# A change to a kernel

A Trainium2 kernel in raw Bass. Each change is traced through the code before it is run; then its result is given, and at the end why.

## The inputs

From the reference program:

~~~python
kernel_name = 'mk_seq_postln_d1_jaxref_r4_5dc73c'
_drawn_inputs = setup_inputs
def setup_inputs(seed: int=0):
    np.random.seed(seed)
    _w = jnp.asarray
    def _L0_attn_setup():
        import jax, jax.numpy as jnp
        import numpy as np
        B, L, D = (8, 1024, 256)
        key = jax.random.key(seed)
        k1, k2, k3, k4, k5 = jax.random.split(key, 5)
        s = 1.0 / np.sqrt(D)
        return {'x': jax.random.normal(k1, (B, L, D), dtype=jnp.float32), 'Wg': jax.random.uniform(k2, (1, D), dtype=jnp.float32, minval=-s, maxval=s), 'bg': jax.random.uniform(k3, (1,), dtype=jnp.float32, minval=-s, maxval=s), 'Wout': jax.random.uniform(k4, (D, D), dtype=jnp.float32, minval=-s, maxval=s), 'bout': jax.random.uniform(k5, (D,), dtype=jnp.float32, minval=-s, maxval=s)}
    _L0_attn_in = _L0_attn_setup()
    def _L0_ffn_setup():
        import jax, jax.numpy as jnp
        import numpy as np
        DIM = 256
        def _reference_tuple_inner(x, W_r, W_k, W_v, mu_r, mu_k):
            B, T, C = x.shape
            x_prev = jnp.concatenate([jnp.zeros((B, 1, C), x.dtype), x[:, :-1, :]], axis=1)
            xr = mu_r * x + (1.0 - mu_r) * x_prev
            xk = mu_k * x + (1.0 - mu_k) * x_prev
            r = jax.nn.sigmoid(jnp.einsum('btc,dc->btd', xr, W_r))
            k = jnp.einsum('btc,dc->btd', xk, W_k)
            k_act = jnp.square(jax.nn.relu(k))
            out = r * jnp.einsum('btc,dc->btd', k_act, W_v)
            new_state = x[:, -1, :]
            return (out, new_state)
        key = jax.random.key(seed)
        ks = jax.random.split(key, 6)
        B, T, C = (8, 512, DIM)
        x = jax.random.normal(ks[0], (B, T, C), dtype=jnp.float32)
        s = 1.0 / np.sqrt(C)
        W_r = jax.random.uniform(ks[1], (C, C), jnp.float32, -s, s)
        W_k = jax.random.uniform(ks[2], (C, C), jnp.float32, -s, s)
        W_v = jax.random.uniform(ks[3], (C, C), jnp.float32, -s, s)
        mu_r = jax.random.uniform(ks[4], (C,), jnp.float32)
        mu_k = jax.random.uniform(ks[5], (C,), jnp.float32)
        return {'x': x, 'W_r': W_r, 'W_k': W_k, 'W_v': W_v, 'mu_r': mu_r, 'mu_k': mu_k}
    _L0_ffn_in = _L0_ffn_setup()
    _d = {'L0_attn_x': _L0_attn_in['x'], 'L0_attn_Wg': _L0_attn_in['Wg'], 'L0_attn_bg': _L0_attn_in['bg'], 'L0_attn_Wout': _L0_attn_in['Wout'], 'L0_attn_bout': _L0_attn_in['bout'], 'L0_ffn_W_r': _L0_ffn_in['W_r'], 'L0_ffn_W_k': _L0_ffn_in['W_k'], 'L0_ffn_W_v': _L0_ffn_in['W_v'], 'L0_ffn_mu_r': _L0_ffn_in['mu_r'], 'L0_ffn_mu_k': _L0_ffn_in['mu_k']}
    _x0 = _d['L0_attn_x']
    _d['L0_attn_x'] = jax.random.normal(jax.random.fold_in(jax.random.key(seed), 1), (2, 2048, 256), dtype=_x0.dtype)
    del _x0
    return _d
def setup_inputs(seed=0):
    import zlib
    import numpy as np
    out = dict(_drawn_inputs(seed))
    spreads = {}
    factors = {'L0_ffn_W_r': 3.084, 'L0_ffn_mu_r': 6.452}
    for name, (base, spread) in spreads.items():
        noise = np.random.default_rng([zlib.crc32(name.encode()), seed]).standard_normal(out[name].shape)
        drawn = base * np.exp(spread * noise) if base else spread * noise
        out[name] = jnp.asarray(drawn.astype(out[name].dtype))
    for name, factor in factors.items():
        out[name] = (out[name] * factor).astype(out[name].dtype)
    return out
~~~

## The kernel

This version passes the check below. Lines that stand in the diff are not repeated here, as marked.

~~~python
from contextlib import ExitStack
import concourse.bass as bass
from concourse import mybir
P = 128
GROUP = 512
TILES = GROUP // P
# ... lines 7 to 13 stand in the diff
    def after(self, n=1):
        return Step(self.j + (self.b + n) // 2, (self.b + n) % 2)
    def count(self, each=1, part=None):
        return (self.j * 2 + self.b) * each + (each if part is None else part)
def build(nc, x, Wg, bg, WoutT, bout, WrT, WkT, WvT, mus, out):
    B, T, C = x.shape
    HALVES = C // P
    STEPS = B * T // GROUP
    assert B == 2 and C == 2 * P and T % GROUP == 0 and STEPS >= 6
    x_steps = x.rearrange("b (j k p) c -> b j p k c", p=P, k=TILES)
    out_steps = out.rearrange("b (j k p) c -> b j p k c", p=P, k=TILES)
# ... lines 25 to 32 stand in the diff
            return ctx.enter_context(nc.semaphore(name))
        wout = sb("wout", [P, HALVES, C])
        wk = sb("wk", [P, HALVES, C])
# ... lines 36 to 42 stand in the diff
        ident = sb("ident", [P, P])
        minus_half = sb("minus_half", [P, TILES])
        minus_one = sb("minus_one", [P, TILES])
        eps = sb("eps", [P, TILES])
# ... lines 47 to 53 stand in the diff
        hidden = [sb(f"hidden{b}", [P, HALVES, GROUP]) for b in range(2)]
        y_tok = [sb(f"y_tok{b}", [P, TILES, C]) for b in range(2)]
        shifted = [sb(f"shifted{b}", [P, 2, HALVES, GROUP + 1]) for b in range(2)]
        out_tok = [sb(f"out_tok{b}", [P, TILES, C]) for b in range(2)]
        dot_terms = sb("dot_terms", [P, 2, TILES, C])
        z1 = sb("z1", [P, TILES, C])
        z2 = sb("z2", [P, TILES, C])
        stats = sb("stats", [P, 2, TILES, 6])
# ... lines 62 to 69 stand in the diff
        pair_gx_attn = [psum(f"pair_gx_attn{h}", [P, GROUP]) for h in range(2)]
# ... lines 71 to 76 stand in the diff
        s_mu = sem("s_mu")
        s_wk = sem("s_wk")
        s_wr = sem("s_wr")
        s_wv = sem("s_wv")
        s_ident = sem("s_ident")
# ... lines 82 to 96 stand in the diff
        s_mom1 = sem("s_mom1")
        s_ln1 = sem("s_ln1")
        s_y = sem("s_y")
        s_yT = sem("s_yT")
        s_carry = sem("s_carry")
        s_shift = sem("s_shift")
        s_mix_k = sem("s_mix_k")
        s_mix_r = sem("s_mix_r")
# ... lines 105 to 110 stand in the diff
        s_rv = sem("s_rv")
        s_z2 = sem("s_z2")
        s_st2 = sem("s_st2")
        s_mom2 = sem("s_mom2")
# ... lines 115 to 150 stand in the diff
            gp.memset(ident[:, :], 0.0).then_inc(s_const, 1)
            pool.wait_ge(s_const, 1)
            gp.affine_select(out=ident[:, :], in_=ident[:, :], compare_op=ALU.not_equal, fill=1.0, base=0,
                             pattern=[[-1, P]], channel_multiplier=1).then_inc(s_ident, 1)
# ... lines 155 to 169 stand in the diff
                gp.tensor_tensor(norm[:, n, 1, :], moments[:, n, :, 0], minus_one[:, :], ALU.mult).then_inc(s_small, 1)
                pool.wait_ge(s_small, step.count(4, 2))
# ... lines 172 to 227 stand in the diff
                act.wait_ge(s_gate, step.count())
                sc.activation(gate[b][:, 2, :], gate[b][:, 1, :], ACT.Identity, scale=-1.0, bias=1.0).then_inc(s_one_minus, 1)
                for k in range(TILES):
                    last = sc.activation(gated_x[b][:, k, :], x_tok[b][:, k, :], ACT.Copy, scale=gate[b][:, 1, k:k + 1])
                last.then_inc(s_gx, 1)
# ... lines 233 to 245 stand in the diff
                for h in range(HALVES):
                    act.wait_ge(s_yT, step.count(2, h + 1))
                    for n in range(2):
# ... lines 249 to 296 stand in the diff
                last.then_inc(s_dot, 1)
# ... lines 298 to 306 stand in the diff
                                         hidden[b][:, h, GROUP - 1:GROUP], ALU.mult, ALU.add).then_inc(s_scan, 1)
            def tile_stats(n, z, s_ready, s_st, s_mom, step):
                for k in range(TILES):
                    if k % 2 == 0:
                        dve.wait_ge(s_ready, step.count(2, k // 2 + 1))
                    last = v.bn_stats(stats[:, n, k, :], z[:, k, :])
                last.then_inc(s_st, 1)
                dve.wait_ge(s_st, step.count())
                v.tensor_copy(settled_dve[:, :], stats[:, n, 0, 0:1])
# ... lines 316 to 327 stand in the diff
                        dve.wait_ge(s_shift, step.count(2, h + 1))
                        v.scalar_tensor_tensor(out=mixed[:, n, h, :], in0=pair_yT_r[h][:, :], scalar=mu[:, n, h:h + 1],
                                               in1=shifted[step.b][:, n, h, 0:GROUP], op0=ALU.mult,
                                               op1=ALU.add).then_inc(s_mix, 1)
            def gate_v(step):
                for h in range(2):
                    dve.wait_ge(s_v, step.count(2, h + 1))
                    dve.wait_ge(s_sig, step.count(2, h + 1))
                    v.tensor_tensor(pair(rv, h), pair_k_v[h][:, :], pair(r_gate, h), ALU.mult).then_inc(s_rv, 1)
# ... lines 337 to 350 stand in the diff
            dve.wait_ge(s_gate_w, 32)
            gate_dot(Step(0, 0))
# ... lines 353 to 384 stand in the diff
                                           gated_x[b][:, k, h * P:(h + 1) * P], ident[:, :])
                    last.then_inc(s_gx_t, 1)
            def token_product(banks, lhs, w, s_done):
                for h in range(2):
                    for k in (2 * h, 2 * h + 1):
                        for c in range(HALVES):
# ... lines 391 to 402 stand in the diff
                        last = t.transpose(pair_yT_r[h][:, k * P:(k + 1) * P],
                                           y_tok[step.b][:, k, h * P:(h + 1) * P], ident[:, :])
# ... lines 405 to 411 stand in the diff
                        last = t.matmul(pair_k_v[h][:, :], wk[:, c, h * P:(h + 1) * P], mixed[:, 0, c, :],
                                        start=(c == 0), stop=(c == HALVES - 1))
                    last.then_inc(s_k, 1)
            def r_product(step):
# ... lines 416 to 445 stand in the diff
    import concourse.bacc as bacc
    from concourse.bass_utils import run_bass_kernel_spmd
    nc = bacc.Bacc("TRN2", target_bir_lowering=False, num_devices=1)
    arrays = {
        "x": L0_attn_x, "Wg": L0_attn_Wg, "bg": L0_attn_bg, "WoutT": np.transpose(L0_attn_Wout), "bout": L0_attn_bout,
        "WrT": np.transpose(L0_ffn_W_r), "WkT": np.transpose(L0_ffn_W_k), "WvT": np.transpose(L0_ffn_W_v),
        "mus": np.transpose(np.stack([L0_ffn_mu_k, L0_ffn_mu_r]).reshape(2, -1, P), (2, 0, 1)),
    }
    arrays = {n: np.ascontiguousarray(a) for n, a in arrays.items()}
    ins = [nc.dram_tensor(n, a.shape, mybir.dt.from_np(a.dtype), kind="ExternalInput").ap() for n, a in arrays.items()]
    out = nc.dram_tensor("out", arrays["x"].shape, F32, kind="ExternalOutput").ap()
    build(nc, *ins, out)
    ran = run_bass_kernel_spmd(nc, [arrays], core_ids=[0])
    return ran.results[0]["out"]
~~~

## The check

Each version is built for the chip and then run in the instruction-level simulator with its race detector on. The run must end, and the outputs must be finite and agree with the reference within bounds. A version can fail by a data race, a semaphore race, a deadlock, NaN or inf, wrong values, a read of memory that it has not written, or a refusal by the build. The simulator fills memory that was never written with NaN and refuses most reads of bytes that still belong to an earlier tile.

## Change 1, to the kernel above

~~~diff
--- before.py
+++ after.py
@@ -7,7 +7,10 @@
 ALU = mybir.AluOpType
 ACT = mybir.ActivationFunctionType
 F32 = mybir.dt.float32
+F32R = mybir.dt.float32r
 EPS = 1e-5
+LO_ROW = 32
+WARM_UP = 16
 class Step:
     def __init__(self, j, b):
         self.j, self.b = j, b
@@ -25,8 +28,8 @@
     def rows(w):
         return w.rearrange("(h p) n -> p h n", p=P)
     with ExitStack() as ctx:
-        def sb(name, shape):
-            return ctx.enter_context(nc.sbuf_tensor(name, shape, F32))
+        def sb(name, shape, dtype=F32):
+            return ctx.enter_context(nc.sbuf_tensor(name, shape, dtype))
         def psum(name, shape):
             return ctx.enter_context(nc.psum_tensor(name, shape, F32))
         def sem(name):
@@ -36,7 +39,14 @@
         wr = sb("wr", [P, HALVES, C])
         wv = sb("wv", [P, HALVES, C])
         wg_rows = sb("wg_rows", [P, C])
-        bout_rows = sb("bout_rows", [P, 2, C])
+        wout_hi = sb("wout_hi", [P, HALVES, C], F32R)
+        wout_lo = sb("wout_lo", [P, HALVES, C], F32R)
+        wv_hi = sb("wv_hi", [P, HALVES, C], F32R)
+        wv_lo = sb("wv_lo", [P, HALVES, C], F32R)
+        bout_row = sb("bout_row", [P, 2, C])
+        bout_parts = sb("bout_parts", [P, 2, C], F32R)
+        bout_hi = sb("bout_hi", [P, 2, C], F32R)
+        ones = sb("ones", [P, P], F32R)
         bg_col = sb("bg_col", [P, 1])
         mu = sb("mu", [P, 2, HALVES])
         one_minus_mu = sb("one_minus_mu", [P, 2, HALVES])
@@ -47,7 +57,6 @@
         settled_pool = sb("settled_pool", [P, 1])
         settled_dve = sb("settled_dve", [P, 1])
         x_tok = [sb(f"x_tok{b}", [P, TILES, C]) for b in range(2)]
-        x_bias = [sb(f"x_bias{b}", [P, TILES, C]) for b in range(2)]
         gated_x = [sb(f"gated_x{b}", [P, TILES, C]) for b in range(2)]
         gate = [sb(f"gate{b}", [P, 3, TILES]) for b in range(2)]
         decay = [sb(f"decay{b}", [P, GROUP]) for b in range(2)]
@@ -62,8 +71,12 @@
         moments = sb("moments", [P, 2, TILES, 2])
         norm = sb("norm", [P, 2, 4, TILES])
         mixed = sb("mixed", [P, 2, HALVES, GROUP])
+        hidden_hi = sb("hidden_hi", [P, HALVES, GROUP], F32R)
+        hidden_lo = sb("hidden_lo", [P, HALVES, GROUP], F32R)
         relu_k = sb("relu_k", [P, HALVES, GROUP])
         k_act = sb("k_act", [P, HALVES, GROUP])
+        k_hi = sb("k_hi", [P, HALVES, GROUP], F32R)
+        k_lo = sb("k_lo", [P, HALVES, GROUP], F32R)
         r_gate = sb("r_gate", [P, TILES, C])
         rv = sb("rv", [P, TILES, C])
         pair_yT_r = [psum(f"pair_yT_r{h}", [P, GROUP]) for h in range(2)]
@@ -71,6 +84,7 @@
         pair_k_v = [psum(f"pair_k_v{h}", [P, GROUP]) for h in range(2)]
         decay_ps = [psum(f"decay_ps{b}", [P, GROUP]) for b in range(2)]
         s_x = [sem(f"s_x{b}") for b in range(2)]
+        s_x_first = [sem(f"s_x_first{k}") for k in range(TILES)]
         s_gate_w = sem("s_gate_w")
         s_bout = sem("s_bout")
         s_wout = sem("s_wout")
@@ -82,15 +96,23 @@
         s_const = sem("s_const")
         s_zeros = sem("s_zeros")
         s_omm = sem("s_omm")
+        s_bias_zero = sem("s_bias_zero")
+        s_bias_hi = sem("s_bias_hi")
+        s_bias = sem("s_bias")
+        s_wout_hi = sem("s_wout_hi")
+        s_wout_lo = sem("s_wout_lo")
+        s_wv_hi = sem("s_wv_hi")
+        s_wv_lo = sem("s_wv_lo")
         s_dot = sem("s_dot")
         s_gate = sem("s_gate")
         s_one_minus = sem("s_one_minus")
         s_gx = sem("s_gx")
-        s_xb = sem("s_xb")
         s_decay_t = sem("s_decay_t")
         s_gx_t = sem("s_gx_t")
         s_decay = sem("s_decay")
         s_scan = sem("s_scan")
+        s_hidden_hi = sem("s_hidden_hi")
+        s_hidden_lo = sem("s_hidden_lo")
         s_attn = sem("s_attn")
         s_z1 = sem("s_z1")
         s_st1 = sem("s_st1")
@@ -105,6 +127,8 @@
         s_k = sem("s_k")
         s_relu = sem("s_relu")
         s_kact = sem("s_kact")
+        s_k_hi = sem("s_k_hi")
+        s_k_lo = sem("s_k_lo")
         s_r = sem("s_r")
         s_sig = sem("s_sig")
         s_v = sem("s_v")
@@ -115,36 +139,47 @@
         s_ln2 = sem("s_ln2")
         s_out = sem("s_out")
         s_stored = [sem(f"s_stored{b}") for b in range(2)]
+        def starts(step, before):
+            return isinstance(step.j, int) and 2 * step.j + step.b < before
+        def all_steps(engine, body):
+            body(Step(0, 0), STEPS - 1)
+            with engine.Fori(0, STEPS // 2 - 2) as i:
+                body(Step(i, 1), 2)
+                body(Step(i, 1).after(1), 2)
+            for n in range(STEPS - 3, STEPS):
+                body(Step(n // 2, n % 2), STEPS - 1 - n)
+        def flat(t):
+            return t[:, :, :].rearrange("p k c -> p (k c)")
         def pair(t, h):
             return t[:, 2 * h:2 * h + 2, :].rearrange("p k c -> p (k c)")
         block = ctx.enter_context(nc.Block())
         @block.sync
         def _(sp):
             def load(step):
-                if not (isinstance(step.j, int) and step.j == 0):
-                    before = step.after(-2)
-                    sp.wait_ge(s_dot, before.count())
-                    sp.wait_ge(s_gx, before.count())
-                    sp.wait_ge(s_xb, before.count())
+                if not starts(step, 2):
+                    sp.wait_ge(s_dot, step.after(-2).count())
+                    sp.wait_ge(s_gx, step.after(-2).count())
+                    sp.wait_ge(s_z1, step.after(-2).count(2))
                 sp.dma_start(x_tok[step.b][:, :, :], x_steps[step.b, step.j]).then_inc(s_x[step.b], 16)
             def store(step):
                 sp.wait_ge(s_out, step.count())
                 sp.dma_start(out_steps[step.b, step.j], out_tok[step.b][:, :, :]).then_inc(s_stored[step.b], 16)
-            load(Step(0, 0))
+            def body(step, to_come):
+                if to_come >= 2:
+                    load(step.after(2))
+                if not starts(step, 1):
+                    store(step.after(-1))
+            for b in range(2):
+                sp.sem_inc(s_stored[b], 16)
+            for k in range(TILES):
+                sp.dma_start(x_tok[0][:, k, :], x_steps[0, 0][:, k, :]).then_inc(s_x_first[k], 16)
             load(Step(0, 1))
-            sp.dma_start(wout[:, :, :], rows(WoutT)).then_inc(s_wout, 16)
             sp.dma_start(wk[:, :, :], rows(WkT)).then_inc(s_wk, 16)
-            load(Step(1, 0))
-            with sp.Fori(0, STEPS // 2 - 2) as i:
-                for b in range(2):
-                    load(Step(i, b).after(3))
-                    store(Step(i, b))
-            load(Step(STEPS // 2 - 1, 1))
-            for j in (STEPS // 2 - 2, STEPS // 2 - 1):
-                for b in range(2):
-                    store(Step(j, b))
+            sp.dma_start(wv[:, :, :], rows(WvT)).then_inc(s_wv, 16)
+            all_steps(sp, body)
+            store(Step(STEPS // 2 - 1, 1))
             for b in range(2):
-                sp.wait_ge(s_stored[b], 16 * (STEPS // 2))
+                sp.wait_ge(s_stored[b], 16 * (STEPS // 2 + 1))
         @block.gpsimd
         def _(pool):
             gp = nc.gpsimd
@@ -155,15 +190,11 @@
             for tile, value in ((minus_half, -0.5), (minus_one, -1.0), (eps, EPS)):
                 gp.memset(tile[:, :], value).then_inc(s_const, 1)
             pool.wait_ge(s_const, 4)
-            def residual_bias(step):
-                b = step.b
-                pool.wait_ge(s_x[b], (step.j + 1) * 16)
-                if not (isinstance(step.j, int) and step.j == 0):
-                    pool.wait_ge(s_z1, step.after(-2).count(2))
-                for h in range(2):
-                    last = gp.tensor_tensor(pair(x_bias[b], h), pair(x_tok[b], h),
-                                            bout_rows[:, :, :].rearrange("p k c -> p (k c)"), ALU.add)
-                last.then_inc(s_xb, 1)
+            def split_hidden(step):
+                for h in range(HALVES):
+                    pool.wait_ge(s_hidden_hi, step.count(2, h + 1))
+                    gp.tensor_tensor(hidden_lo[:, h, :], hidden[step.b][:, h, :], hidden_hi[:, h, :].bitcast(F32),
+                                     ALU.subtract).then_inc(s_hidden_lo, 1)
             def scale_and_offset(n, s_small, s_moments, step):
                 pool.wait_ge(s_moments, step.count())
                 gp.tensor_tensor(norm[:, n, 0, :], moments[:, n, :, 1], eps[:, :], ALU.add).then_inc(s_small, 1)
@@ -172,56 +203,57 @@
                 gp.tensor_tensor(norm[:, n, 2, :], norm[:, n, 0, :], minus_half[:, :], ALU.pow).then_inc(s_small, 1)
                 pool.wait_ge(s_small, step.count(4, 3))
                 gp.tensor_tensor(norm[:, n, 3, :], norm[:, n, 1, :], norm[:, n, 2, :], ALU.mult).then_inc(s_small, 1)
-                pool.wait_ge(s_small, step.count(4, 4))
-                gp.tensor_tensor(settled_pool[:, :], norm[:, n, 3, 0:1], norm[:, n, 2, 0:1], ALU.mult)
-            def norm1(step):
-                scale_and_offset(0, s_ln1, s_mom1, step)
-                for k in range(TILES):
-                    gp.tensor_scalar(y_tok[step.b][:, k, :], z1[:, k, :], norm[:, 0, 2, k:k + 1],
-                                     norm[:, 0, 3, k:k + 1], ALU.mult, ALU.add).then_inc(s_y, 1)
             def residual2(step):
-                pool.wait_ge(s_out, step.after(-1).count())
+                if not starts(step, 1):
+                    pool.wait_ge(s_out, step.after(-1).count())
                 for h in range(2):
                     pool.wait_ge(s_rv, step.count(2, h + 1))
                     gp.tensor_tensor(pair(z2, h), pair(rv, h), pair(y_tok[step.b], h), ALU.add).then_inc(s_z2, 1)
             def norm2(step):
-                if not (isinstance(step.j, int) and step.j == 0):
-                    pool.wait_ge(s_stored[step.b], step.j * 16)
-                scale_and_offset(1, s_ln2, s_mom2, step)
+                if not starts(step, 2):
+                    pool.wait_ge(s_stored[step.b], step.j * 16 + 16)
+                pool.wait_ge(s_ln2, step.count(4, 4))
+                gp.tensor_tensor(settled_pool[:, :], norm[:, 1, 3, 0:1], norm[:, 1, 2, 0:1], ALU.mult)
                 for k in range(TILES):
                     last = gp.tensor_scalar(out_tok[step.b][:, k, :], z2[:, k, :], norm[:, 1, 2, k:k + 1],
                                             norm[:, 1, 3, k:k + 1], ALU.mult, ALU.add)
                 last.then_inc(s_out, 1)
             def body(step, to_come):
-                if to_come >= 2:
-                    residual_bias(step.after(2))
                 if to_come >= 1:
-                    norm1(step.after(1))
+                    scale_and_offset(0, s_ln1, s_mom1, step.after(1))
+                if to_come >= 2:
+                    split_hidden(step.after(2))
+                if not starts(step, 1):
+                    scale_and_offset(1, s_ln2, s_mom2, step.after(-1))
+                    norm2(step.after(-1))
                 residual2(step)
-                norm2(step)
-            pool.wait_ge(s_bout, 32)
-            residual_bias(Step(0, 0))
-            residual_bias(Step(0, 1))
-            norm1(Step(0, 0))
-            with pool.Fori(0, STEPS // 2 - 1) as i:
-                for b in range(2):
-                    body(Step(i, b), 2)
-            for b in range(2):
-                body(Step(STEPS // 2 - 1, b), 1 - b)
+            pool.wait_ge(s_wout_hi, 1)
+            gp.tensor_tensor(flat(wout_lo), flat(wout), flat(wout_hi).bitcast(F32), ALU.subtract).then_inc(s_wout_lo, 1)
+            split_hidden(Step(0, 0))
+            scale_and_offset(0, s_ln1, s_mom1, Step(0, 0))
+            split_hidden(Step(0, 1))
+            pool.wait_ge(s_wv_hi, 1)
+            gp.tensor_tensor(flat(wv_lo), flat(wv), flat(wv_hi).bitcast(F32), ALU.subtract).then_inc(s_wv_lo, 1)
+            all_steps(pool, body)
+            last_step = Step(STEPS // 2 - 1, 1)
+            scale_and_offset(1, s_ln2, s_mom2, last_step)
+            norm2(last_step)
         @block.scalar
         def _(act):
             sc = nc.scalar
             act.dma_start(wg_rows[:, :], Wg.to_broadcast([P, C])).then_inc(s_gate_w, 16)
             act.dma_start(bg_col[:, :], bg.rearrange("(a n) -> a n", a=1).to_broadcast([P, 1])).then_inc(s_gate_w, 16)
-            for h in range(2):
-                act.dma_start(bout_rows[:, h, :], bout.rearrange("(a n) -> a n", a=1).to_broadcast([P, C])).then_inc(s_bout, 16)
+            act.dma_start(wout[:, :, :], rows(WoutT)).then_inc(s_wout, 16)
+            for row in (0, LO_ROW):
+                for k in range(2):
+                    act.dma_start(bout_row[row:row + 1, k, :], bout.rearrange("(a n) -> a n", a=1)).then_inc(s_bout, 16)
             act.dma_start(mu[:, :, :], mus).then_inc(s_mu, 16)
             act.dma_start(wr[:, :, :], rows(WrT)).then_inc(s_wr, 16)
-            act.dma_start(wv[:, :, :], rows(WvT)).then_inc(s_wv, 16)
+            sc.preload_act_table(ACT.Sigmoid)
             def gate_and_gated_x(step):
                 b = step.b
                 act.wait_ge(s_dot, step.count())
-                if not (isinstance(step.j, int) and step.j == 0):
+                if not starts(step, 2):
                     act.wait_ge(s_decay_t, step.after(-2).count())
                     act.wait_ge(s_gx_t, step.after(-2).count(2))
                 sc.activation(gate[b][:, 1, :], gate[b][:, 0, :], ACT.Sigmoid, bias=bg_col[:, 0:1]).then_inc(s_gate, 1)
@@ -233,13 +265,13 @@
             def copy_decay(step):
                 b = step.b
                 act.wait_ge(s_decay_t, step.count())
-                if not (isinstance(step.j, int) and step.j == 0):
+                if not starts(step, 2):
                     act.wait_ge(s_scan, step.after(-2).count(2))
                 sc.activation(decay[b][:, :], decay_ps[b][:, :], ACT.Copy).then_inc(s_decay, 1)
             def shift(step):
                 b = step.b
                 w = shifted[b]
-                if not (isinstance(step.j, int) and step.j == 0):
+                if not starts(step, 2):
                     act.wait_ge(s_mix_r, step.after(-2).count(2))
                 sc.activation(w[:, :, :, 0:1], w[:, :, :, GROUP:GROUP + 1], ACT.Copy).then_inc(s_carry, 1)
                 act.wait_ge(s_carry, step.count())
@@ -249,48 +281,66 @@
                         last = sc.activation(w[:, n, h, 1:GROUP + 1], pair_yT_r[h][:, :], ACT.Copy,
                                              scale=one_minus_mu[:, n, h:h + 1])
                     last.then_inc(s_shift, 1)
-            def relu_squared(step):
-                for h in range(HALVES):
-                    act.wait_ge(s_k, step.count(2, h + 1))
-                    sc.activation(relu_k[:, h, :], pair_k_v[h][:, :], ACT.Relu).then_inc(s_relu, 1)
-                for h in range(HALVES):
-                    act.wait_ge(s_relu, step.count(2, h + 1))
-                    sc.activation(k_act[:, h, :], relu_k[:, h, :], ACT.Square).then_inc(s_kact, 1)
+            def hidden_high(step):
+                for h in range(HALVES):
+                    act.wait_ge(s_scan, step.count(2, h + 1))
+                    sc.activation(hidden_hi[:, h, :], hidden[step.b][:, h, :], ACT.Copy).then_inc(s_hidden_hi, 1)
+            def norm1(step):
+                act.wait_ge(s_ln1, step.count(4))
+                for k in range(TILES):
+                    sc.activation(y_tok[step.b][:, k, :], z1[:, k, :], ACT.Identity, scale=norm[:, 0, 2, k:k + 1],
+                                  bias=norm[:, 0, 3, k:k + 1]).then_inc(s_y, 1)
+            def relu_squared(step, h):
+                act.wait_ge(s_k, step.count(2, h + 1))
+                sc.activation(relu_k[:, h, :], pair_k_v[h][:, :], ACT.Relu).then_inc(s_relu, 1)
+                act.wait_ge(s_relu, step.count(2, h + 1))
+                sc.activation(k_act[:, h, :], relu_k[:, h, :], ACT.Square).then_inc(s_kact, 1)
+                act.wait_ge(s_kact, step.count(2, h + 1))
+                sc.activation(k_hi[:, h, :], k_act[:, h, :], ACT.Copy).then_inc(s_k_hi, 1)
             def r_sigmoid(step):
                 for h in range(2):
                     act.wait_ge(s_r, step.count(2, h + 1))
                     sc.activation(pair(r_gate, h), pair_yT_r[h][:, :], ACT.Sigmoid).then_inc(s_sig, 1)
             def body(step, to_come):
+                shift(step)
                 if to_come >= 2:
                     gate_and_gated_x(step.after(2))
-                relu_squared(step)
+                relu_squared(step, 0)
+                if to_come >= 2:
+                    copy_decay(step.after(2))
+                relu_squared(step, 1)
+                if to_come >= 2:
+                    hidden_high(step.after(2))
                 r_sigmoid(step)
-                if to_come >= 2:
-                    copy_decay(step.after(2))
                 if to_come >= 1:
-                    shift(step.after(1))
+                    norm1(step.after(1))
             act.wait_ge(s_gate_w, 32)
             gate_and_gated_x(Step(0, 0))
             copy_decay(Step(0, 0))
+            act.wait_ge(s_wout, 16)
+            sc.activation(flat(wout_hi), flat(wout), ACT.Copy).then_inc(s_wout_hi, 1)
             gate_and_gated_x(Step(0, 1))
             copy_decay(Step(0, 1))
+            hidden_high(Step(0, 0))
+            hidden_high(Step(0, 1))
+            act.wait_ge(s_wv, 16)
+            sc.activation(flat(wv_hi), flat(wv), ACT.Copy).then_inc(s_wv_hi, 1)
+            norm1(Step(0, 0))
             act.wait_ge(s_omm, 1)
             act.wait_ge(s_zeros, 4)
-            shift(Step(0, 0))
-            with act.Fori(0, STEPS // 2 - 1) as i:
-                for b in range(2):
-                    body(Step(i, b), 2)
-            for b in range(2):
-                body(Step(STEPS // 2 - 1, b), 1 - b)
+            all_steps(act, body)
         @block.vector
         def _(dve):
             v = nc.vector
             def gate_dot(step):
                 b = step.b
-                dve.wait_ge(s_x[b], (step.j + 1) * 16)
-                if not (isinstance(step.j, int) and step.j == 0):
+                if not starts(step, 1):
+                    dve.wait_ge(s_x[b], (step.j + b) * 16)
+                if not starts(step, 2):
                     dve.wait_ge(s_gate, step.after(-2).count())
                 for k in range(TILES):
+                    if starts(step, 1):
+                        dve.wait_ge(s_x_first[k], 16)
                     last = v.tensor_tensor_reduce(out=dot_terms[:, b, k, :], in0=x_tok[b][:, k, :], in1=wg_rows[:, :],
                                                   scale=1.0, scalar=0.0, op0=ALU.mult, op1=ALU.add,
                                                   accum_out=gate[b][:, 0, k:k + 1])
@@ -298,9 +348,10 @@
             def scan(step):
                 b = step.b
                 dve.wait_ge(s_decay, step.count())
-                if not (isinstance(step.j, int) and step.j == 0):
+                if not starts(step, 2):
                     dve.wait_ge(s_scan, step.after(-2).count(2))
-                    dve.wait_ge(s_attn, step.after(-2).count(2))
+                    dve.wait_ge(s_hidden_hi, step.after(-2).count(2))
+                    dve.wait_ge(s_hidden_lo, step.after(-2).count(2))
                 for h in range(HALVES):
                     dve.wait_ge(s_gx_t, step.count(2, h + 1))
                     v.tensor_tensor_scan(hidden[b][:, h, :], decay[b][:, :], pair_gx_attn[h][:, :],
@@ -316,12 +367,13 @@
                 for k in range(TILES):
                     last = v.bn_aggr(moments[:, n, k, :], stats[:, n, k, :])
                 last.then_inc(s_mom, 1)
-            def residual1(step):
-                dve.wait_ge(s_xb, step.count())
+            def residual1(step, banks=pair_gx_attn):
                 for h in range(2):
                     dve.wait_ge(s_attn, step.count(2, h + 1))
-                    v.tensor_tensor(pair(z1, h), pair_gx_attn[h][:, :], pair(x_bias[step.b], h), ALU.add).then_inc(s_z1, 1)
-                tile_stats(0, z1, s_z1, s_st1, s_mom1, step)
+                    v.tensor_tensor(pair(z1, h), banks[h][:, :], pair(x_tok[step.b], h), ALU.add).then_inc(s_z1, 1)
+            def split_k(step, h):
+                dve.wait_ge(s_k_hi, step.count(2, h + 1))
+                v.tensor_tensor(k_lo[:, h, :], k_act[:, h, :], k_hi[:, h, :].bitcast(F32), ALU.subtract).then_inc(s_k_lo, 1)
             def mix(step):
                 for n, s_mix in ((0, s_mix_k), (1, s_mix_r)):
                     for h in range(HALVES):
@@ -337,14 +389,19 @@
             def body(step, to_come):
                 if to_come >= 2:
                     gate_dot(step.after(2))
+                mix(step)
                 if to_come >= 1:
                     residual1(step.after(1))
+                    tile_stats(0, z1, s_z1, s_st1, s_mom1, step.after(1))
+                split_k(step, 0)
                 if to_come >= 2:
                     scan(step.after(2))
+                split_k(step, 1)
+                if not starts(step, 1):
+                    tile_stats(1, z2, s_z2, s_st2, s_mom2, step.after(-1))
                 gate_v(step)
-                if to_come >= 1:
-                    mix(step.after(1))
-                tile_stats(1, z2, s_z2, s_st2, s_mom2, step)
+            v.memset(flat(bout_parts).bitcast(F32), 0.0).then_inc(s_bias_zero, 1)
+            v.memset(ones[:, :].bitcast(F32), 1.0).then_inc(s_bias_zero, 1)
             for b in range(2):
                 v.memset(hidden[b][:, :, GROUP - 1:GROUP], 0.0).then_inc(s_zeros, 1)
                 v.memset(shifted[b][:, :, :, GROUP:GROUP + 1], 0.0).then_inc(s_zeros, 1)
@@ -353,32 +410,37 @@
             gate_dot(Step(0, 1))
             dve.wait_ge(s_mu, 16)
             v.tensor_scalar(one_minus_mu[:, :, :], mu[:, :, :], -1.0, 1.0, ALU.mult, ALU.add).then_inc(s_omm, 1)
-            dve.wait_ge(s_omm, 1)
+            dve.wait_ge(s_bout, 16 * 4)
+            dve.wait_ge(s_bias_zero, 2)
+            v.tensor_copy(bout_parts[0:1, :, :], bout_row[0:1, :, :]).then_inc(s_bias, 1)
+            v.tensor_copy(bout_hi[LO_ROW:LO_ROW + 1, :, :], bout_row[LO_ROW:LO_ROW + 1, :, :]).then_inc(s_bias_hi, 1)
+            dve.wait_ge(s_bias_hi, 1)
+            v.tensor_tensor(bout_parts[LO_ROW:LO_ROW + 1, :, :], bout_row[LO_ROW:LO_ROW + 1, :, :],
+                            bout_hi[LO_ROW:LO_ROW + 1, :, :].bitcast(F32), ALU.subtract).then_inc(s_bias, 1)
             dve.wait_ge(s_zeros, 4)
             scan(Step(0, 0))
-            residual1(Step(0, 0))
             scan(Step(0, 1))
-            mix(Step(0, 0))
-            with dve.Fori(0, STEPS // 2 - 1) as i:
-                for b in range(2):
-                    body(Step(i, b), 2)
-            for b in range(2):
-                body(Step(STEPS // 2 - 1, b), 1 - b)
+            residual1(Step(0, 0), pair_k_v)
+            tile_stats(0, z1, s_z1, s_st1, s_mom1, Step(0, 0))
+            all_steps(dve, body)
+            tile_stats(1, z2, s_z2, s_st2, s_mom2, Step(STEPS // 2 - 1, 1))
         @block.tensor
         def _(pe):
             t = nc.tensor
             def transpose_gated(step):
                 b = step.b
                 pe.wait_ge(s_one_minus, step.count())
-                if not (isinstance(step.j, int) and step.j == 0):
+                if not starts(step, 2):
                     pe.wait_ge(s_decay, step.after(-2).count())
                 for k in range(TILES):
                     last = t.transpose(decay_ps[b][:, k * P:(k + 1) * P],
                                        gate[b][:, 2, k:k + 1].to_broadcast([P, P]), ident[:, :])
                 last.then_inc(s_decay_t, 1)
                 pe.wait_ge(s_gx, step.count())
-                if not (isinstance(step.j, int) and step.j == 0 and b == 0):
+                if not starts(step, 2):
                     pe.wait_ge(s_z1, step.after(-1).count(2))
+                if not starts(step, 1) and starts(step, 2):
+                    pe.wait_ge(s_scan, 2)
                 for h in range(HALVES):
                     for k in range(TILES):
                         last = t.transpose(pair_gx_attn[h][:, k * P:(k + 1) * P],
@@ -391,12 +453,26 @@
                             last = t.matmul(banks[h][:, (k % 2) * C:(k % 2 + 1) * C], lhs[:, c, k * P:(k + 1) * P],
                                             w[:, c, :], start=(c == 0), stop=(c == HALVES - 1))
                     last.then_inc(s_done, 1)
-            def attn(step):
-                pe.wait_ge(s_scan, step.count(2))
-                token_product(pair_gx_attn, hidden[step.b], wout, s_attn)
+            def split_token_product(banks, x_hi, x_lo, w_hi, w_lo, s_done, bias=False):
+                for h in range(2):
+                    if bias:
+                        t.matmul(banks[h][:, :], ones[:, :], flat(bout_parts), start=True, stop=False)
+                    for k in (2 * h, 2 * h + 1):
+                        columns = banks[h][:, (k % 2) * C:(k % 2 + 1) * C]
+                        for n, (x_part, w_part, c) in enumerate(
+                                [(x, w, c) for c in range(HALVES) for x, w in ((x_lo, w_hi), (x_hi, w_lo), (x_hi, w_hi))]):
+                            final = n == 3 * HALVES - 1
+                            last = t.matmul(columns, x_part[:, c, k * P:(k + 1) * P], w_part[:, c, :],
+                                            start=(n == 0 and not bias), stop=final and (k % 2 == 1 or not bias),
+                                            skip_group_check=bias)
+                    last.then_inc(s_done, 1)
+            def attn(step, banks=pair_gx_attn):
+                pe.wait_ge(s_hidden_hi, step.count(2))
+                pe.wait_ge(s_hidden_lo, step.count(2))
+                split_token_product(banks, hidden_hi, hidden_lo, wout_hi, wout_lo, s_attn, bias=True)
             def transpose_y(step):
                 pe.wait_ge(s_y, step.count(4))
-                if not (isinstance(step.j, int) and step.j == 0 and step.b == 0):
+                if not starts(step, 1):
                     pe.wait_ge(s_sig, step.after(-1).count(2))
                 for h in range(HALVES):
                     for k in range(TILES):
@@ -405,7 +481,7 @@
                     last.then_inc(s_yT, 1)
             def k_product(step):
                 pe.wait_ge(s_mix_k, step.count(2))
-                if not (isinstance(step.j, int) and step.j == 0 and step.b == 0):
+                if not starts(step, 1):
                     pe.wait_ge(s_rv, step.after(-1).count(2))
                 for h in range(HALVES):
                     for c in range(HALVES):
@@ -416,30 +492,32 @@
                 pe.wait_ge(s_mix_r, step.count(2))
                 token_product(pair_yT_r, mixed[:, 1], wr, s_r)
             def v_product(step):
-                pe.wait_ge(s_kact, step.count(2))
-                token_product(pair_k_v, k_act, wv, s_v)
+                pe.wait_ge(s_k_hi, step.count(2))
+                pe.wait_ge(s_k_lo, step.count(2))
+                split_token_product(pair_k_v, k_hi, k_lo, wv_hi, wv_lo, s_v)
             def body(step, to_come):
                 transpose_y(step)
                 if to_come >= 1:
                     attn(step.after(1))
                 k_product(step)
+                if to_come >= 2:
+                    transpose_gated(step.after(2))
                 r_product(step)
-                if to_come >= 2:
-                    transpose_gated(step.after(2))
                 v_product(step)
             pe.wait_ge(s_ident, 1)
+            for _ in range(WARM_UP):
+                t.matmul(pair_k_v[0][:, 0:P], ident[:, :], ident[:, :], start=True, stop=True)
             transpose_gated(Step(0, 0))
-            pe.wait_ge(s_wout, 16)
-            attn(Step(0, 0))
+            pe.wait_ge(s_wout_hi, 1)
+            pe.wait_ge(s_wout_lo, 1)
+            pe.wait_ge(s_bias, 2)
             transpose_gated(Step(0, 1))
+            attn(Step(0, 0), pair_k_v)
             pe.wait_ge(s_wk, 16)
             pe.wait_ge(s_wr, 16)
-            pe.wait_ge(s_wv, 16)
-            with pe.Fori(0, STEPS // 2 - 1) as i:
-                for b in range(2):
-                    body(Step(i, b), 2)
-            for b in range(2):
-                body(Step(STEPS // 2 - 1, b), 1 - b)
+            pe.wait_ge(s_wv_hi, 1)
+            pe.wait_ge(s_wv_lo, 1)
+            all_steps(pe, body)
 def kernel(L0_attn_x, L0_attn_Wg, L0_attn_bg, L0_attn_Wout, L0_attn_bout, L0_ffn_W_r, L0_ffn_W_k, L0_ffn_W_v,
            L0_ffn_mu_r, L0_ffn_mu_k):
     import numpy as np
~~~

### Trace

1. The diff in order:
- Constants: `F32R`, `LO_ROW = 32`, `WARM_UP = 16`; `sb` gains a dtype.
- SBUF: `bout_rows` and `x_bias` go. `wout_hi/lo`, `wv_hi/lo`, `bout_row`, `bout_parts`, `bout_hi`, `ones`, `hidden_hi/lo` and `k_hi/lo` arrive. `hidden_hi` and `hidden_lo` are single, while `hidden` stays double.
- Semaphores: `s_xb` goes. `s_x_first[k]`, bias, weight split, hidden split and k split semaphores arrive.
- `starts`, `all_steps` and `flat` are new; step (0,0) is peeled from the loop.
- sync: first tile in four loads, `s_stored` pre-incremented by 16, new load waits.
- gpsimd: `split_hidden` replaces the residual bias, norm1 moves to scalar, norm2 comes a step later.
- scalar: weight and bias loads, `hidden_high`, `norm1`, `k_hi`, new order.
- vector: bias parts, `residual1` from chosen banks, `split_k`, new order.
- tensor: warm-up into `pair_k_v[0]`, split products, and `transpose_gated(Step(0, 1))` now precedes `attn(Step(0, 0), pair_k_v)`.

2. Loop coverage. `all_steps` runs step 0, then Fori pairs (i,1), (i+1,0) for i = 0..STEPS/2-3, that is, steps 1 to STEPS-4, then STEPS-3 to STEPS-1. With STEPS = 8 (2*2048/512) that is 0; 1..4; 5,6,7, with `to_come` 2,1,0 at the end. Every step occurs once.

3. x arrival. `s_x[0]` no longer counts step 0. `gate_dot` waits for `(step.j + b) * 16`: step (1,0) needs 16, its own load; (0,1) needs 16; (1,1) needs 32. The four `s_x_first` waits cover step 0. The counts agree.

4. Store counts. After the pre-increment, `norm2` at (1,0) waits for `step.j*16+16` = 32, hence one store. Inside the loop at (0,0) the wait is 16, met by `sem_inc`. The first store can only start after `s_out` 1, so it cannot stand in for that increment. The final wait of 16*5 equals 1+4 increments.

5. Bias. `bout_parts` is zeroed in full, and rows 0 and 32 are then written after `s_bias_zero` 2. `bout_row` rows 0 and 32 are loaded by four DMAs, and `s_bout` is awaited at 64. `ones` is set before `s_bias_zero` 2, which precedes both `s_bias` increments. PE waits for `s_bias` 2. No unwritten byte is read. Both inputs of the subtraction start at partition 32, in one quadrant. In PSUM the bias matmul opens the whole bank with `start=True`, and the later column matmuls have `start=False`, so they add. The cleared bits do not spoil the sum.

6. Is the prologue free of a deadlock? PE's `transpose_gated(Step(0, 1))` follows waits for `s_wout_hi`, `s_wout_lo` and `s_bias`. Scalar makes `wout_hi` after `copy_decay(Step(0, 0))`, pool makes `wout_lo` first of its work, and vector makes the bias before its first scan. PE then waits for `s_scan` 2 from scan (0,0), which needs only `s_decay` 1 and `s_gx_t` 2. All are reachable. Then `attn(0,0)` needs hidden_hi 2 and hidden_lo 2, both from early work.

7. `pair_k_v` borrowed by attn (0,0). The first `k_product` waits for `s_mix_k` 2. That mix descends from `s_shift`, `s_yT`, `s_y`, `s_ln1`, `s_mom1` and `s_z1`, so `residual1` has read both banks. `pair_gx_attn` for (0,1): `attn(Step(0,1))` waits for `s_hidden_hi` 4, which follows `s_scan` 4. Both are ordered.

8. Single `hidden_hi` in the steady state: can `hidden_high(n+2)` overwrite it before `attn(n+1)` has read it? It waits for `s_scan` of n+2. That scan waits for `s_gx_t` of n+2, and those transposes wait for `s_z1` of n+1, which follows `s_attn` of n+1. Attn in turn waited for `s_hidden_lo` of n+1, so pool's read is over too. In the steady state the reuse is ordered.

9. The same question in the prologue, where the order differs. Scalar issues `hidden_high(Step(0, 0))` and then `hidden_high(Step(0, 1))`. The second waits for `s_scan` >= 3 at h=0 and writes `hidden_hi[:, 0, :]`.
- `s_scan` 3 comes from scan (0,1). Its waits are `s_decay` 2 and `s_gx_t` 3; `starts(step, 2)` skips the waits for `s_hidden_hi` and `s_hidden_lo`.
- `s_gx_t` 3 comes from `transpose_gated(Step(0, 1))`. It skips the `s_z1` wait, takes only `s_scan` 2 in its place, and stands before `attn(Step(0, 0), pair_k_v)` on PE.
- Vector also has `scan(Step(0, 1))` before `residual1(Step(0, 0), pair_k_v)`.
So no wait leads from attn (0,0) to this write. Attn (0,0) reads `hidden_hi[:, 0, ...]` in every group. Pool's `split_hidden(Step(0, 0))` reads it as well, and nothing orders that read before the second write either. This is a write-after-read race on `hidden_hi` by ScalarE against TensorE and GpSimd. Separate engines synchronize only through semaphores, as the Trainium skill's overview states.

10. `hidden_lo` in the prologue: pool's `split_hidden(Step(0, 1))` follows `scale_and_offset(0, ..., Step(0, 0))`, which waits for `s_mom1` 1, hence after `s_z1` and attn (0,0). Only the hi half lacks such a link.

11. Remaining places. z1 reuse: `residual1(n+1)` follows `mix(n)`, behind `s_y` of n. `mixed` is rewritten after `s_yT` of n, which follows r_product of n-1 in PE order. `k_hi` is rewritten after `s_k` of n, past v_product of n-1. In a body, PE's gated transposes need `s_z1` of n+1, available before `split_k`, and scalar's `copy_decay` then frees vector's scan. No cycle appears.

12. Weighing: a fault stands, the unordered overwrite of `hidden_hi` by step (0,1) while step (0,0) is still to be read. It exists on every schedule as a missing order. Wrong values could also follow, but a detector would meet the race at the first pair of accesses. The forecast is a data race in the prologue.

Verdict before the run: it fails with a data race (chance of passing: 4 in 100).

### Result

The version failed with a data race.

~~~text
RaceCondition: Single-core race (core 0)
WRITE(hidden_hi) without proper synchronization with prior op READ(hidden_hi) which is Pool instruction #12, but this WRITE is only synchronized with Pool instructions through #11.
Prior Instruction I-152 :  PL TensorTensor wait:S[s_hidden_hi]>=1 out=[dt.float32r@hidden_lo_set:[[1024, 128], [1, 512]]] in=[dt.float32@hidden0_set:[[1024, 128], [1, 512]], dt.float32@hidden_hi_set:[[1024, 128], [1, 512]]] op=AluOpType.subtract  update:S[s_hidden_lo]++1
Current Instruction I-453 : ACT Activation wait:S[s_scan]>=3 out=[dt.float32r@hidden_hi_set:[[1024, 128], [1, 512]]] in=[dt.float32@hidden1_set:[[1024, 128], [1, 512]], 0, 1, 0] func=ActivationFunctionType.Copy  update:S[s_hidden_hi]++1
~~~

## Why change 1 failed

Another version passed the same check. Against the failing version (the hunks that bear on the fault; 4 others are left out):

~~~diff
--- before.py
+++ after.py
@@ -71,8 +71,8 @@
         moments = sb("moments", [P, 2, TILES, 2])
         norm = sb("norm", [P, 2, 4, TILES])
         mixed = sb("mixed", [P, 2, HALVES, GROUP])
-        hidden_hi = sb("hidden_hi", [P, HALVES, GROUP], F32R)
-        hidden_lo = sb("hidden_lo", [P, HALVES, GROUP], F32R)
+        hidden_hi = [sb(f"hidden_hi{b}", [P, HALVES, GROUP], F32R) for b in range(2)]
+        hidden_lo = [sb(f"hidden_lo{b}", [P, HALVES, GROUP], F32R) for b in range(2)]
         relu_k = sb("relu_k", [P, HALVES, GROUP])
         k_act = sb("k_act", [P, HALVES, GROUP])
         k_hi = sb("k_hi", [P, HALVES, GROUP], F32R)
@@ -193,7 +193,7 @@
             def split_hidden(step):
                 for h in range(HALVES):
                     pool.wait_ge(s_hidden_hi, step.count(2, h + 1))
-                    gp.tensor_tensor(hidden_lo[:, h, :], hidden[step.b][:, h, :], hidden_hi[:, h, :].bitcast(F32),
+                    gp.tensor_tensor(hidden_lo[step.b][:, h, :], hidden[step.b][:, h, :], hidden_hi[step.b][:, h, :].bitcast(F32),
                                      ALU.subtract).then_inc(s_hidden_lo, 1)
             def scale_and_offset(n, s_small, s_moments, step):
                 pool.wait_ge(s_moments, step.count())
@@ -284,7 +283,7 @@
             def hidden_high(step):
                 for h in range(HALVES):
                     act.wait_ge(s_scan, step.count(2, h + 1))
-                    sc.activation(hidden_hi[:, h, :], hidden[step.b][:, h, :], ACT.Copy).then_inc(s_hidden_hi, 1)
+                    sc.activation(hidden_hi[step.b][:, h, :], hidden[step.b][:, h, :], ACT.Copy).then_inc(s_hidden_hi, 1)
             def norm1(step):
                 act.wait_ge(s_ln1, step.count(4))
                 for k in range(TILES):
@@ -455,21 +454,19 @@
                     last.then_inc(s_done, 1)
             def split_token_product(banks, x_hi, x_lo, w_hi, w_lo, s_done, bias=False):
                 for h in range(2):
-                    if bias:
-                        t.matmul(banks[h][:, :], ones[:, :], flat(bout_parts), start=True, stop=False)
                     for k in (2 * h, 2 * h + 1):
                         columns = banks[h][:, (k % 2) * C:(k % 2 + 1) * C]
+                        if bias:
+                            t.matmul(columns, ones[:, :], bout_parts[:, :], start=True, stop=False)
                         for n, (x_part, w_part, c) in enumerate(
                                 [(x, w, c) for c in range(HALVES) for x, w in ((x_lo, w_hi), (x_hi, w_lo), (x_hi, w_hi))]):
-                            final = n == 3 * HALVES - 1
                             last = t.matmul(columns, x_part[:, c, k * P:(k + 1) * P], w_part[:, c, :],
-                                            start=(n == 0 and not bias), stop=final and (k % 2 == 1 or not bias),
-                                            skip_group_check=bias)
+                                            start=(n == 0 and not bias), stop=(n == 3 * HALVES - 1))
                     last.then_inc(s_done, 1)
             def attn(step, banks=pair_gx_attn):
                 pe.wait_ge(s_hidden_hi, step.count(2))
                 pe.wait_ge(s_hidden_lo, step.count(2))
-                split_token_product(banks, hidden_hi, hidden_lo, wout_hi, wout_lo, s_attn, bias=True)
+                split_token_product(banks, hidden_hi[step.b], hidden_lo[step.b], wout_hi, wout_lo, s_attn, bias=True)
             def transpose_y(step):
                 pe.wait_ge(s_y, step.count(4))
                 if not starts(step, 1):
~~~

The fault is a write-after-read race on the single `hidden_hi` in the prologue. Scalar issues `hidden_high(Step(0, 0))` and then `hidden_high(Step(0, 1))`. The second waits only for `s_scan` (0+1)*2+1 = 3 before it overwrites `hidden_hi[:, 0, :]`: I-453. Pool's `split_hidden(Step(0, 0))` reads those bytes behind `s_hidden_hi` 1: I-152.

`scan(Step(0, 1))` skips its `s_hidden_hi` and `s_hidden_lo` waits through `starts(step, 2)`. Its gated transposes stand before `attn(Step(0, 0), pair_k_v)` on PE. From Pool they inherit only `pe.wait_ge(s_ident, 1)` and the later `pe.wait_ge(s_wout_lo, 1)`. That subtraction immediately precedes the read on Pool, so it is likely the #11 that the message names.

From the code, no wait ties the overwrite to the Pool read or to the PE reads in attn (0,0). In the loop, the transposes' `s_z1` wait supplies the link.

The repair makes `hidden_hi` and `hidden_lo` lists of two, indexed by `step.b` in the writer, the Pool split and `attn`. Step (0,1) then writes other bytes, which is a cure. The next reuse is two steps on and ordered.

A chip can be harmed: the skill's overview says engines synchronize only through semaphores, so step (0,1) data could enter the (0,0) split and product. Not run.

The trace in hindsight. The forecast was right. Step 9 decided it: it derived `s_scan` 3, the skipped waits and the PE order, and named the Pool read that the message reports. Step 8's loop chain and step 10's `s_mom1` chain for `hidden_lo` hold when recounted.

Step 6 has two slips. "needs only `s_decay` 1 and `s_gx_t` 2" omits `dve.wait_ge(s_zeros, 4)`, printed just before the scan. "pool makes `wout_lo` first of its work" overlooks the memsets and `affine_select` issued earlier. Neither makes a cycle.

The attn read of the same bytes, also named in step 9, is not in the message; its missing order follows from the code. The printed hunks of the passing version leave the prologue order alone, but four hunks are not shown, so step 6's finding of no deadlock rests on the code.

To carry over. When a change adds a single buffer beside a double-buffered one and skips the reuse waits for the first two steps, check whether the prologue writes step 1 before every engine has read step 0, even if the loop's chain orders the reuse.
